# Embedding gather, three-layer compressed interaction network and top MLP

A Trainium2 kernel in raw Bass, and a series of changes to it. Each change is traced through the code, then its result is given.

GpSimd gathers 39 embedding rows per sample, ScalarE lays them out and stores them to DRAM, and the sync queue loads them back per super of four 8-sample blocks into `x_pairs`, `x_scale` and `x_diag`, each double-buffered by parity. VectorE forms pairwise products, TensorE transposes them through `pt_bank` and multiplies them by the layer-0 weights into `x1_bank`. Layer 1 runs in ten field chunks per block through a ring of four PSUM banks, consumed by VectorE into `acc` and by ScalarE into `scaled`, and GpSimd's `folds` adds these into `x2` in six steps. `form_g` contracts `x2` with `x_diag` into `g_bank`, `layer2` reuses that bank once per 16 blocks and once more at the end, and a three-layer MLP closes the kernel. Every order between engines, and between dependent adds on GpSimd, is held by a counted semaphore.

## The inputs

The reference program's inputs, by name, type and shape:

~~~text
dense_ctx: float32 [1024, 16]
ids: int32 [1024, 39]
tbl_0: float32 [12500, 16]
tbl_1: float32 [1000, 16]
tbl_2: float32 [125000, 16]
tbl_3: float32 [125000, 16]
tbl_4: float32 [1250, 16]
tbl_5: float32 [12500, 16]
tbl_6: float32 [1250, 16]
tbl_7: float32 [12500, 16]
tbl_8: float32 [125000, 16]
tbl_9: float32 [1250, 16]
tbl_10: float32 [125000, 16]
tbl_11: float32 [1250, 16]
tbl_12: float32 [1000, 16]
tbl_13: float32 [1000, 16]
tbl_14: float32 [1000, 16]
tbl_15: float32 [1250, 16]
tbl_16: float32 [12500, 16]
tbl_17: float32 [125000, 16]
tbl_18: float32 [12500, 16]
tbl_19: float32 [1000, 16]
tbl_20: float32 [12500, 16]
tbl_21: float32 [1000, 16]
tbl_22: float32 [1000, 16]
tbl_23: float32 [1250, 16]
tbl_24: float32 [12500, 16]
tbl_25: float32 [125000, 16]
tbl_26: float32 [1250, 16]
tbl_27: float32 [12500, 16]
tbl_28: float32 [12500, 16]
tbl_29: float32 [1000, 16]
tbl_30: float32 [1000, 16]
tbl_31: float32 [125000, 16]
tbl_32: float32 [12500, 16]
tbl_33: float32 [1000, 16]
tbl_34: float32 [1250, 16]
tbl_35: float32 [1250, 16]
tbl_36: float32 [1250, 16]
tbl_37: float32 [1000, 16]
tbl_38: float32 [125000, 16]
W_top1: float32 [400, 512]
b_top1: float32 [512]
W_top2: float32 [512, 256]
b_top2: float32 [256]
W_top3: float32 [256, 1]
L0_rec_W0: float32 [128, 1521]
L0_rec_b0: float32 [128]
L0_rec_W1: float32 [128, 4992]
L0_rec_b1: float32 [128]
L0_rec_W2: float32 [128, 4992]
L0_rec_b2: float32 [128]
~~~

## The kernel

This version passes the check below.

~~~python
from contextlib import ExitStack
import concourse.bass as bass
from concourse import mybir
B, F, D, H = 1024, 39, 16, 128
P = 128
BLOCK_B = P // D
BLOCKS = B // BLOCK_B
SUPER = 4
SUPERS = BLOCKS // SUPER
PAIRS = SUPERS // 2
PAIR_BLOCKS = 2 * SUPER
GROUP_B = 128
GROUPS = B // GROUP_B
GROUP_BLOCKS = GROUP_B // BLOCK_B
LAG = 2
BANK = 512
RS = (F + 1) // 2
R_TILE = 3
TILES = -(-RS // R_TILE)
TILE_R = [min(R_TILE, RS - R_TILE * t) for t in range(TILES)]
SLOT_TILES = [[0, 1], [2, 3], [4, 5], [6]]
CHUNK_J = 4
CHUNKS = -(-F // CHUNK_J)
T_BANKS = 4
DVE_CHUNKS = [0, 2, 3, 5, 7, 8]
ACT_CHUNKS = [1, 4, 6, 9]
MACS = CHUNK_J * len(DVE_CHUNKS)
FOLDS = 6
FOLD_READ = [1, 1, 2, 3]
ROW = 60
EXT = F + RS - 1
GC = F + 1
BD_W = BLOCK_B * GC
H1, H2 = 512, 256
ZPAD = LAG * BLOCK_B
GATHER_A = 20
GATHER_B = F - GATHER_A
def chunk_fields(c):
    return min(CHUNK_J, F - CHUNK_J * c)
def wait(engine, semaphore, value):
    if isinstance(value, int) and value <= 0:
        return
    engine.wait_ge(semaphore, value)
def t_consumer(k_local):
    n, c = divmod(k_local, CHUNKS)
    if c in DVE_CHUNKS:
        return "dve", MACS * n + CHUNK_J * (DVE_CHUNKS.index(c) + 1)
    return "act", len(ACT_CHUNKS) * n + ACT_CHUNKS.index(c) + 1
def dlrm_cin_tower(nc, dense_t, ids, tables, w_top1, b_top1, w_top2, b_top2, w_top3,
                   w0_a, w0_b, b0, w1_t, b1, w2_t, b2, out):
    f32, f32r, i32 = mybir.dt.float32, mybir.dt.float32r, mybir.dt.int32
    ALU, ACT = mybir.AluOpType, mybir.ActivationFunctionType
    AX = mybir.AxisListType
    rows_dram = nc.dram_tensor("x0_rows", ((GROUPS + 1) * GROUP_B * D, ROW), f32)[:, :]
    rows_by_block = rows_dram.rearrange("(n p) c -> p n c", p=P)
    rows_by_group = rows_dram.rearrange("(g b d) c -> b g (d c)", b=GROUP_B, d=D)
    ctx = ExitStack()
    with ctx:
        def sb(name, shape, dt=f32):
            return ctx.enter_context(nc.sbuf_tensor(name, shape, dt))
        def sem(name):
            return ctx.enter_context(nc.semaphore(name))
        w1_hi, w1_lo = sb("w1_hi", [P, F * H], f32r), sb("w1_lo", [P, F * H], f32r)
        w2 = sb("w2", [P, F, H])
        w0_hi, w0_lo = sb("w0_hi", [P, TILES, H], f32r), sb("w0_lo", [P, TILES, H], f32r)
        wt1 = sb("wt1", [P, 4, H1])
        wt2 = sb("wt2", [P, 4, H2])
        wt3 = sb("wt3", [P, 2])
        bt1, bt2 = sb("bt1", [P, 4]), sb("bt2", [P, 2])
        b_cin = sb("b_cin", [P, 2])
        b_cin16 = sb("b_cin16", [P, 2])
        acc_start = sb("acc_start", [P, CHUNK_J, H])
        dense = sb("dense", [D, B])
        ident = sb("ident", [P, P])
        ids_all = sb("ids_all", [P, GROUPS + 1, F], i32)
        idx_a, idx_b = sb("idx_a", [P, GATHER_A], i32), sb("idx_b", [P, GATHER_B], i32)
        emb = sb("emb", [P, F, D])
        rows = sb("rows", [P, D, ROW])
        x_pairs = [sb(f"x_pairs{i}", [P, SUPER, EXT]) for i in range(2)]
        x_scale = [sb(f"x_scale{i}", [P, SUPER, F]) for i in range(2)]
        x_diag = [sb(f"x_diag{i}", [P, SUPER, BD_W]) for i in range(2)]
        prod = [sb(f"prod{i}", [P, SUPER, R_TILE * F]) for i in range(2)]
        pt_hi = [sb(f"pt_hi{i}", [P, BANK], f32r) for i in range(2)]
        pt_lo = [sb(f"pt_lo{i}", [P, BANK], f32r) for i in range(2)]
        x1_hi = [sb(f"x1_hi{i}", [P, BANK], f32r) for i in range(2)]
        x1_lo = [sb(f"x1_lo{i}", [P, BANK], f32r) for i in range(2)]
        acc = [sb(f"acc{i}", [P, CHUNK_J, H]) for i in range(2)]
        scaled = [sb(f"scaled{i}", [P, CHUNK_J * H]) for i in range(len(ACT_CHUNKS))]
        fold = sb("fold", [P, CHUNK_J * H])
        x2 = [sb(f"x2_{i}", [P, H]) for i in range(2)]
        g_all = sb("g_all", [P, GC, GROUP_B])
        z0 = sb("z0", [P, B])
        z1, z2 = sb("z1", [P, ZPAD + B]), sb("z2", [P, ZPAD + B])
        h1 = sb("h1", [P, 4, B])
        h2 = sb("h2", [P, 2, B])
        y = sb("y", [1, B])
        W1_PART = F * H // 4
        w1_stage = [h1[:, :, :].rearrange("p a b -> p (a b)")[:, i * W1_PART:(i + 1) * W1_PART]
                    for i in range(3)] + [h2[:, :, :].rearrange("p a b -> p (a b)")[:, 0:W1_PART]]
        w0_stage_a, w0_stage_b = z1[:, 0:TILES * H], z2[:, 0:TILES * H]
        w0_sum = z0[:, 0:TILES * H]
        t_bank = [ctx.enter_context(nc.psum_tensor(f"t_bank{i}", [P, BANK], f32)) for i in range(T_BANKS)]
        pt_bank = [ctx.enter_context(nc.psum_tensor(f"pt_bank{i}", [P, BANK], f32)) for i in range(2)]
        x1_bank = ctx.enter_context(nc.psum_tensor("x1_bank", [P, BANK], f32))
        g_bank = ctx.enter_context(nc.psum_tensor("g_bank", [P, BANK], f32))
        ids_loaded, w0_loaded = sem("ids_loaded"), sem("w0_loaded")
        w1_loaded = sem("w1_loaded")
        bias_loaded, start_loaded = sem("bias_loaded"), sem("start_loaded")
        w2_loaded, top_loaded = sem("w2_loaded"), sem("top_loaded")
        zeroed = sem("zeroed")
        idx_ready = sem("idx_ready")
        gathered_a, gathered_b = sem("gathered_a"), sem("gathered_b")
        rows_made, rows_stored = sem("rows_made"), sem("rows_stored")
        pairs_loaded = [sem("pairs_loaded0"), sem("pairs_loaded1")]
        scale_loaded = [sem("scale_loaded0"), sem("scale_loaded1")]
        diag_loaded = [sem("diag_loaded0"), sem("diag_loaded1")]
        b16_ready = sem("b16_ready")
        w0_summed, w_hi_ready, w_lo_ready = sem("w0_summed"), sem("w_hi_ready"), sem("w_lo_ready")
        prod_ready, tr_ready = sem("prod_ready"), sem("tr_ready")
        hi_ready, lo_ready = sem("hi_ready"), sem("lo_ready")
        l0_done = sem("l0_done")
        x1hi_ready, x1lo_ready, z0_ready = sem("x1hi_ready"), sem("x1lo_ready"), sem("z0_ready")
        t_ready = sem("t_ready")
        mac_done = sem("mac_done")
        scaled_ready = sem("scaled_ready")
        fold_step = sem("fold_step")
        g_ready, g_stored = sem("g_ready"), sem("g_stored")
        z1_stored = sem("z1_stored")
        z2_ready, z2_stored = sem("z2_ready"), sem("z2_stored")
        z0_biased = sem("z0_biased")
        h1_ready, h1_stored = sem("h1_ready"), sem("h1_stored")
        h2_ready, h2_stored = sem("h2_ready"), sem("h2_stored")
        y_ready, y_stored, y_written = sem("y_ready"), sem("y_stored"), sem("y_written")
        block = ctx.enter_context(nc.Block())
        def mlp_bank(i):
            return (t_bank + pt_bank + [x1_bank, g_bank])[i]
        def x_window(buf, t):
            base = buf[:, :, R_TILE * t:R_TILE * t + F]
            (ps, pn), (bs, bn), (js, jn) = base.ap
            return bass.AP(tensor=base.tensor, offset=base.offset,
                           ap=[[ps, pn], [bs, bn], [1, TILE_R[t]], [js, jn]])
        @block.sync
        def _(sp):
            sp.dma_start(ids_all[:, 0:GROUPS, :], ids.rearrange("(g p) f -> p g f", p=P)).then_inc(ids_loaded, 16)
            sp.dma_start(w0_stage_a, w0_a).then_inc(w0_loaded, 16)
            sp.dma_start(w0_stage_b, w0_b).then_inc(w0_loaded, 16)
            sp.dma_start(b_cin[:, 0:1], b0).then_inc(bias_loaded, 16)
            sp.dma_start(b_cin[:, 1:2], b2).then_inc(bias_loaded, 16)
            for i in range(4):
                sp.dma_start(w1_stage[i], w1_t[:, i * W1_PART:(i + 1) * W1_PART]).then_inc(w1_loaded, 16)
            sp.wait_ge(zeroed, 1)
            sp.dma_start(acc_start[:, 0, :], b1.partition_broadcast(P)).then_inc(start_loaded, 16)
            sp.dma_start(w2[:, :, :].rearrange("p j h -> p (j h)"), w2_t).then_inc(w2_loaded, 16)
            def load_pairs(s, par):
                sp.dma_start(x_pairs[par][:, :, :], rows_by_block[:, bass.ds(SUPER * s, SUPER), 1:1 + EXT])\
                  .then_inc(pairs_loaded[par], 16)
            def load_scale(s, par):
                sp.dma_start(x_scale[par][:, :, :], rows_by_block[:, bass.ds(SUPER * s, SUPER), 1:1 + F])\
                  .then_inc(scale_loaded[par], 16)
            def load_diag(s, par):
                for i in reversed(range(BLOCK_B)):
                    r = slice(D * i, D * (i + 1))
                    sp.dma_start(x_diag[par][r, :, GC * i:GC * (i + 1)],
                                 rows_by_block[r, bass.ds(SUPER * s, SUPER), 0:GC])\
                      .then_inc(diag_loaded[par], 16)
            def step(s, par, last):
                wait(sp, g_ready, SUPER * s)
                load_diag(s + 1, 1 - par)
                if last:
                    return
                wait(sp, prod_ready, TILES * (s + 1))
                wait(sp, rows_stored, row_stores(s + 2))
                load_pairs(s + 2, par)
                wait(sp, fold_step, FOLDS * SUPER * (s + 1))
                load_scale(s + 2, par)
            def row_stores(s):
                return 16 * (s // 4 + 1)
            sp.wait_ge(rows_stored, 16)
            sp.wait_ge(zeroed, 4)
            load_pairs(0, 0)
            load_scale(0, 0)
            load_diag(0, 0)
            load_pairs(1, 1)
            load_scale(1, 1)
            step(0, 0, False)
            step(1, 1, False)
            sp.dma_start(wt1[:, 0:3, :], w_top1[0:3 * P, :].rearrange("(t p) n -> p t n", p=P)).then_inc(top_loaded, 16)
            sp.dma_start(wt1[0:D, 3, :], w_top1[3 * P:3 * P + D, :]).then_inc(top_loaded, 16)
            sp.dma_start(wt2[:, :, :], w_top2.rearrange("(t p) n -> p t n", p=P)).then_inc(top_loaded, 16)
            sp.dma_start(wt3[:, :], w_top3).then_inc(top_loaded, 16)
            sp.dma_start(bt1[:, :], b_top1).then_inc(top_loaded, 16)
            sp.dma_start(bt2[:, :], b_top2).then_inc(top_loaded, 16)
            sp.dma_start(dense[:, :], dense_t).then_inc(top_loaded, 16)
            with sp.Fori(0, (SUPERS - 4) // 4) as g:
                for i in range(4):
                    s = 4 * g + 2 + i
                    wait(sp, g_ready, SUPER * s)
                    load_diag(s + 1, 1 - i % 2)
                    wait(sp, prod_ready, TILES * (s + 1))
                    wait(sp, rows_stored, 16 * g + 32)
                    load_pairs(s + 2, i % 2)
                    wait(sp, fold_step, FOLDS * SUPER * (s + 1))
                    load_scale(s + 2, i % 2)
            step(SUPERS - 2, 0, True)
            sp.wait_ge(y_stored, 1)
            sp.dma_start(out, y[:, :]).then_inc(y_written, 16)
            sp.wait_ge(y_written, 16)
        @block.gpsimd
        def _(pool):
            pool.memset(acc_start[:, :, :], 0.0).then_inc(zeroed, 1)
            pool.memset(ids_all[:, GROUPS, :], 0).then_inc(zeroed, 1)
            pool.wait_ge(ids_loaded, 16)
            def take_idx(dst, group, first, n, already):
                wait(pool, rows_made, already)
                pool.tensor_copy(dst[:, :], ids_all[:, bass.ds(group, 1), first:first + n]
                                 .rearrange("p g f -> p (g f)")).then_inc(idx_ready, 1)
            def gather(f):
                idx, at, done = (idx_a, f, gathered_a) if f < GATHER_A else (idx_b, f - GATHER_A, gathered_b)
                pool.indirect_dma_start(out=emb[:, f, :], out_offset=None, in_=tables[f],
                                        in_offset=bass.IndirectOffsetOnAxis(ap=idx[:, at:at + 1], axis=0))\
                    .then_inc(done, 16)
            take_idx(idx_a, 0, 0, GATHER_A, 0)
            take_idx(idx_b, 0, GATHER_A, GATHER_B, 0)
            pool.wait_ge(idx_ready, 2)
            for f in range(F):
                gather(f)
            pool.memset(rows[:, :, 0:1], 1.0)
            pool.memset(rows[:, :, ROW - 1:ROW], 0.0).then_inc(zeroed, 1)
            pool.memset(x_diag[0][:, :, :], 0.0)
            pool.memset(x_diag[1][:, :, :], 0.0).then_inc(zeroed, 1)
            pool.memset(ident[:, :], 0.0).then_inc(zeroed, 1)
            pool.wait_ge(zeroed, 5)
            pool.affine_select(out=ident[:, :], in_=ident[:, :], compare_op=ALU.not_equal, fill=1.0,
                               base=0, pattern=[[-1, P]], channel_multiplier=1).then_inc(zeroed, 1)
            pool.memset(g_all[:, :, 0:ZPAD], 0.0).then_inc(zeroed, 1)
            take_idx(idx_a, 1, 0, GATHER_A, 1)
            pool.wait_ge(idx_ready, 3)
            for f in range(GATHER_A):
                gather(f)
            def folds(n, nb):
                a = acc[nb % 2][:, :, :].rearrange("p c h -> p (c h)")
                s1, s2 = CHUNK_J * H // 2, CHUNK_J * H // 4
                w3 = chunk_fields(ACT_CHUNKS[3]) * H
                wait(pool, scaled_ready, 4 * n + 2)
                wait(pool, fold_step, FOLDS * n)
                pool.tensor_tensor(fold[:, :], scaled[0][:, :], scaled[1][:, :], ALU.add).then_inc(fold_step, 1)
                wait(pool, scaled_ready, 4 * n + 3)
                wait(pool, fold_step, FOLDS * n + 1)
                pool.tensor_tensor(fold[:, :], fold[:, :], scaled[2][:, :], ALU.add).then_inc(fold_step, 1)
                wait(pool, scaled_ready, 4 * n + 4)
                wait(pool, fold_step, FOLDS * n + 2)
                pool.tensor_tensor(fold[:, 0:w3], fold[:, 0:w3], scaled[3][:, 0:w3], ALU.add).then_inc(fold_step, 1)
                wait(pool, mac_done, MACS * (n + 1))
                wait(pool, fold_step, FOLDS * n + 3)
                pool.tensor_tensor(fold[:, :], fold[:, :], a, ALU.add).then_inc(fold_step, 1)
                wait(pool, fold_step, FOLDS * n + 4)
                pool.tensor_tensor(fold[:, 0:s1], fold[:, 0:s1], fold[:, s1:2 * s1], ALU.add).then_inc(fold_step, 1)
                wait(pool, fold_step, FOLDS * n + 5)
                wait(pool, g_ready, n - 1)
                pool.tensor_tensor(x2[nb % 2][:, :], fold[:, 0:s2], fold[:, s2:2 * s2], ALU.add).then_inc(fold_step, 1)
            def pair(p, lot, group):
                fields = {"a": list(range(GATHER_A)), "b": list(range(GATHER_A, F)), None: []}[lot]
                if lot == "a":
                    take_idx(idx_a, group, 0, GATHER_A, group)
                    wait(pool, idx_ready, 2 * group + 1)
                elif lot == "b":
                    take_idx(idx_b, group, GATHER_A, GATHER_B, group)
                    wait(pool, idx_ready, 2 * group + 2)
                for nb in range(PAIR_BLOCKS):
                    folds(PAIR_BLOCKS * p + nb, nb)
                    take = -(-len(fields) // (PAIR_BLOCKS - nb))
                    for f in fields[:take]:
                        gather(f)
                    fields = fields[take:]
            pair(0, "b", 1)
            with pool.Fori(0, GROUPS - 1) as g:
                pair(2 * g + 1, "a", g + 2)
                pair(2 * g + 2, "b", g + 2)
            pair(PAIRS - 1, None, None)
            pool.wait_ge(gathered_a, 16 * GATHER_A * (GROUPS + 1))
            pool.wait_ge(gathered_b, 16 * GATHER_B * (GROUPS + 1))
        @block.scalar
        def _(act):
            def store_rows(g):
                wait(act, gathered_a, 16 * GATHER_A * (g + 1))
                wait(act, gathered_b, 16 * GATHER_B * (g + 1))
                wait(act, rows_stored, 16 * g)
                nc.scalar.copy(rows[:, :, 1:1 + F], emb[:, :, :].rearrange("p f d -> p d f"))
                nc.scalar.copy(rows[:, :, 1 + F:1 + EXT], emb[:, 0:EXT - F, :].rearrange("p f d -> p d f"))\
                    .then_inc(rows_made, 1)
                wait(act, rows_made, g + 1)
                act.dma_start(rows_by_group[:, bass.ds(g, 1), :],
                              rows[:, :, :].rearrange("p d (o c) -> p o (d c)", o=1)).then_inc(rows_stored, 16)
            act.wait_ge(w0_summed, 1)
            nc.scalar.copy(w0_hi[:, :, :].rearrange("p t h -> p (t h)"), w0_sum).then_inc(w_hi_ready, 1)
            act.wait_ge(w1_loaded, 64)
            for i in range(4):
                nc.scalar.copy(w1_hi[:, i * W1_PART:(i + 1) * W1_PART], w1_stage[i]).then_inc(w_hi_ready, 1)
            act.wait_ge(zeroed, 3)
            store_rows(0)
            def tile_hi(u, par, t):
                wait(act, tr_ready, u + 1)
                wait(act, l0_done, u - 1)
                k = TILE_R[t] * F
                nc.scalar.copy(pt_hi[par][0:k, :], pt_bank[par][0:k, :]).then_inc(hi_ready, 1)
            def x1_high(s, par):
                wait(act, l0_done, TILES * (s + 1))
                wait(act, t_ready, CHUNKS * SUPER * (s - 1))
                nc.scalar.activation(x1_hi[par][:, :], x1_bank[:, :], ACT.Identity, bias=b_cin[:, 0:1])\
                    .then_inc(x1hi_ready, 1)
            def scale_chunk(n, nb, a):
                c = ACT_CHUNKS[a]
                par, q = nb // SUPER, nb % SUPER
                wait(act, t_ready, CHUNKS * n + c + 1)
                wait(act, fold_step, FOLDS * (n - 1) + FOLD_READ[a])
                for i in range(chunk_fields(c)):
                    j = CHUNK_J * c + i
                    last = nc.scalar.activation(scaled[a][:, i * H:(i + 1) * H],
                                                t_bank[(CHUNKS * nb + c) % T_BANKS][:, i * H:(i + 1) * H],
                                                ACT.Copy, scale=x_scale[par][:, q, j:j + 1])
                last.then_inc(scaled_ready, 1)
            def store_g(m, slot):
                wait(act, g_ready, m + 1)
                nc.scalar.copy(g_all[:, :, BLOCK_B * slot:BLOCK_B * (slot + 1)],
                               g_bank[:, 0:BD_W].rearrange("p (b c) -> p c b", c=GC)).then_inc(g_stored, 1)
            def pair(p, half, first=False, last=False):
                for nb in range(PAIR_BLOCKS):
                    n, par, q = PAIR_BLOCKS * p + nb, nb // SUPER, nb % SUPER
                    s = 2 * p + par
                    tiles = [] if last and par else SLOT_TILES[q]
                    u0 = TILES * (s + 1)
                    if q == 0:
                        wait(act, scale_loaded[par], 16 * (p + 1))
                    if tiles:
                        tile_hi(u0 + tiles[0], (TILES * (1 - par) + tiles[0]) % 2, tiles[0])
                    scale_chunk(n, nb, 0)
                    if len(tiles) > 1:
                        tile_hi(u0 + tiles[1], (TILES * (1 - par) + tiles[1]) % 2, tiles[1])
                    if q == SUPER - 1 and tiles:
                        x1_high(s + 1, 1 - par)
                    scale_chunk(n, nb, 1)
                    if not (first and nb < LAG):
                        store_g(n - LAG, PAIR_BLOCKS * half + nb)
                    scale_chunk(n, nb, 2)
                    scale_chunk(n, nb, 3)
            def store_z(g, lo, width, stored):
                wait(act, g_stored, stored)
                nc.scalar.copy(z1[:, bass.ds(lo, width)], g_all[:, 0, 0:width]).then_inc(z1_stored, 1)
                wait(act, z2_ready, g + 1)
                nc.scalar.activation(z2[:, bass.ds(lo, width)], g_bank[:, 0:width], ACT.Identity,
                                     bias=b_cin16[:, 1:2]).then_inc(z2_stored, 1)
            act.wait_ge(bias_loaded, 32)
            act.wait_ge(w_lo_ready, 5)
            for t in range(TILES):
                tile_hi(t, t % 2, t)
            x1_high(0, 0)
            act.wait_ge(zeroed, 7)
            act.wait_ge(b16_ready, 1)
            pair(0, 0, first=True)
            store_rows(1)
            with act.Fori(0, GROUPS - 1) as g:
                pair(2 * g + 1, 1)
                store_z(g, GROUP_B * g, GROUP_B, GROUP_BLOCKS * (g + 1) - LAG)
                pair(2 * g + 2, 0)
                store_rows(g + 2)
            pair(PAIRS - 1, 1, last=True)
            store_z(GROUPS - 1, GROUP_B * (GROUPS - 1), GROUP_B, GROUP_BLOCKS * GROUPS - LAG)
            for i in range(LAG):
                store_g(BLOCKS - LAG + i, i)
            store_z(GROUPS, B, ZPAD, BLOCKS)
            act.wait_ge(z0_ready, SUPERS)
            nc.scalar.activation(z0[:, :], z0[:, :], ACT.Identity, bias=b_cin16[:, 0:1]).then_inc(z0_biased, 1)
            act.wait_ge(top_loaded, 16 * 7)
            for i in range(8):
                half, m = divmod(i, 4)
                act.wait_ge(h1_ready, i + 1)
                nc.scalar.activation(h1[:, m, half * BANK:(half + 1) * BANK], mlp_bank(i)[:, :], ACT.Relu,
                                     bias=bt1[:, m:m + 1]).then_inc(h1_stored, 1)
            for i in range(4):
                half, m = divmod(i, 2)
                act.wait_ge(h2_ready, i + 1)
                nc.scalar.activation(h2[:, m, half * BANK:(half + 1) * BANK], mlp_bank(i)[:, :], ACT.Relu,
                                     bias=bt2[:, m:m + 1]).then_inc(h2_stored, 1)
            act.wait_ge(y_ready, 1)
            nc.scalar.copy(y[:, 0:BANK], mlp_bank(4)[0:1, :])
            nc.scalar.copy(y[:, BANK:B], mlp_bank(5)[0:1, :]).then_inc(y_stored, 1)
            act.wait_ge(rows_stored, 16 * (GROUPS + 1))
        @block.vector
        def _(dve):
            dve.wait_ge(bias_loaded, 32)
            nc.vector.tensor_scalar(b_cin16[:, :], b_cin[:, :], float(D), None, ALU.mult).then_inc(b16_ready, 1)
            dve.wait_ge(w0_loaded, 32)
            nc.vector.tensor_tensor(w0_sum, w0_stage_a, w0_stage_b, ALU.add).then_inc(w0_summed, 1)
            dve.wait_ge(w0_summed, 1)
            dve.wait_ge(w_hi_ready, 1)
            nc.vector.tensor_tensor(w0_lo[:, :, :].rearrange("p t h -> p (t h)"), w0_sum,
                                    w0_hi[:, :, :].rearrange("p t h -> p (t h)").bitcast(f32),
                                    ALU.subtract).then_inc(w_lo_ready, 1)
            for i in range(4):
                part = slice(i * W1_PART, (i + 1) * W1_PART)
                dve.wait_ge(w_hi_ready, i + 2)
                nc.vector.tensor_tensor(w1_lo[:, part], w1_stage[i], w1_hi[:, part].bitcast(f32),
                                        ALU.subtract).then_inc(w_lo_ready, 1)
            def product(par, t, u, loads):
                if t == 0:
                    wait(dve, pairs_loaded[par], 16 * loads)
                wait(dve, tr_ready, u - 1)
                r = TILE_R[t]
                a = x_pairs[par][:, :, 0:F].unsqueeze(2).to_broadcast([P, SUPER, r, F])
                upar = (TILES * par + t) % 2
                nc.vector.tensor_tensor(prod[upar][:, :, 0:r * F].rearrange("p q (r j) -> p q r j", r=r),
                                        a, x_window(x_pairs[par], t), ALU.mult).then_inc(prod_ready, 1)
            def tile_lo(u, par, t):
                wait(dve, hi_ready, u + 1)
                wait(dve, l0_done, u - 1)
                k = TILE_R[t] * F
                nc.vector.tensor_tensor(pt_lo[par][0:k, :], pt_bank[par][0:k, :], pt_hi[par][0:k, :].bitcast(f32),
                                        ALU.subtract).then_inc(lo_ready, 1)
            def x1_low(s, par):
                wait(dve, x1hi_ready, s + 1)
                nc.vector.scalar_tensor_tensor(x1_lo[par][:, :], x1_bank[:, :], b_cin[:, 0:1],
                                               x1_hi[par][:, :].bitcast(f32), ALU.add, ALU.subtract)\
                    .then_inc(x1lo_ready, 1)
                nc.vector.tensor_reduce(z0[:, bass.ds(SUPER * BLOCK_B * s, SUPER * BLOCK_B)],
                                        x1_bank[:, :].rearrange("p (b d) -> p b d", d=D), AX.X, ALU.add)\
                    .then_inc(z0_ready, 1)
            def mac_chunk(n, nb, i):
                c = DVE_CHUNKS[i]
                par, q = nb // SUPER, nb % SUPER
                wait(dve, t_ready, CHUNKS * n + c + 1)
                if i == 0:
                    wait(dve, fold_step, FOLDS * (n - 2) + 4)
                for x in range(CHUNK_J):
                    if i:
                        wait(dve, mac_done, MACS * n + CHUNK_J * (i - 1) + x + 1)
                    j = CHUNK_J * c + x
                    nc.vector.scalar_tensor_tensor(acc[nb % 2][:, x, :],
                                                   t_bank[(CHUNKS * nb + c) % T_BANKS][:, x * H:(x + 1) * H],
                                                   x_scale[par][:, q, j:j + 1],
                                                   acc[nb % 2][:, x, :] if i else acc_start[:, x, :],
                                                   ALU.mult, ALU.add).then_inc(mac_done, 1)
            def pair(p, first=False, last=False):
                for nb in range(PAIR_BLOCKS):
                    n, par, q = PAIR_BLOCKS * p + nb, nb // SUPER, nb % SUPER
                    s = 2 * p + par
                    tiles = [] if last and par else SLOT_TILES[q]
                    u0, upar = TILES * (s + 1), TILES * (1 - par)
                    s_next, q_next = (s, q + 1) if q < SUPER - 1 else (s + 1, 0)
                    par_next = par if q < SUPER - 1 else 1 - par
                    next_last = last and (par or q == SUPER - 1)
                    nxt = [] if next_last else SLOT_TILES[q_next]
                    if q == 0:
                        wait(dve, scale_loaded[par], 16 * (p + 1))
                    def make(i):
                        if i < len(nxt):
                            product(1 - par_next, nxt[i], TILES * (s_next + 1) + nxt[i], p + 2)
                    mac_chunk(n, nb, 0)
                    if tiles:
                        tile_lo(u0 + tiles[0], (upar + tiles[0]) % 2, tiles[0])
                    mac_chunk(n, nb, 1)
                    make(0)
                    mac_chunk(n, nb, 2)
                    if len(tiles) > 1:
                        tile_lo(u0 + tiles[1], (upar + tiles[1]) % 2, tiles[1])
                    if q == SUPER - 1 and tiles:
                        x1_low(s + 1, 1 - par)
                    mac_chunk(n, nb, 3)
                    make(1)
                    mac_chunk(n, nb, 4)
                    mac_chunk(n, nb, 5)
            dve.wait_ge(start_loaded, 16)
            product(0, 0, 0, 1)
            product(0, 1, 1, 1)
            for t in range(TILES):
                tile_lo(t, t % 2, t)
                if t + 2 < TILES:
                    product(0, t + 2, t + 2, 1)
                else:
                    product(1, t + 2 - TILES, t + 2, 1)
            x1_low(0, 0)
            pair(0, first=True)
            with dve.Fori(1, PAIRS - 1) as p:
                pair(p)
            pair(PAIRS - 1, last=True)
        @block.tensor
        def _(pe):
            def transpose_tile(u, par, t):
                wait(pe, prod_ready, u + 1)
                wait(pe, lo_ready, u - 1)
                k = TILE_R[t] * F
                for q in range(SUPER):
                    last = nc.tensor.transpose(pt_bank[par][0:k, q * P:(q + 1) * P], prod[par][:, q, 0:k], ident[:, :])
                last.then_inc(tr_ready, 1)
            def layer0_tile(u, par, t, s):
                wait(pe, lo_ready, u + 1)
                if t == 0:
                    wait(pe, z0_ready, s)
                k = TILE_R[t] * F
                terms = [(w0_hi, pt_hi), (w0_lo, pt_hi), (w0_hi, pt_lo)]
                for i, (w, x) in enumerate(terms):
                    last = nc.tensor.matmul(x1_bank[:, :], w[0:k, t, :], x[par][0:k, :],
                                            start=(t == 0 and i == 0), stop=(t == TILES - 1 and i == 2))
                last.then_inc(l0_done, 1)
            def layer1_chunk(n, nb, c):
                par, q = nb // SUPER, nb % SUPER
                k_local = CHUNKS * nb + c
                bank, w = t_bank[k_local % T_BANKS], chunk_fields(c) * H
                free, count = t_consumer((k_local - T_BANKS) % (CHUNKS * PAIR_BLOCKS))
                if k_local >= T_BANKS or not isinstance(n, int) or n >= PAIR_BLOCKS:
                    per_block = MACS if free == "dve" else len(ACT_CHUNKS)
                    base = (n - nb) * per_block - (0 if k_local >= T_BANKS else PAIR_BLOCKS * per_block)
                    wait(pe, mac_done if free == "dve" else scaled_ready, base + count)
                cols, rhs = slice(q * P, (q + 1) * P), slice(CHUNK_J * c * H, CHUNK_J * c * H + w)
                terms = [(x1_hi, w1_hi), (x1_hi, w1_lo), (x1_lo, w1_hi)]
                for i, (x, wt) in enumerate(terms):
                    last = nc.tensor.matmul(bank[:, 0:w], x[par][:, cols], wt[:, rhs], start=(i == 0), stop=(i == 2))
                last.then_inc(t_ready, 1)
            def form_g(m, mb, stored_z):
                par, q = mb // SUPER, mb % SUPER
                wait(pe, fold_step, FOLDS * (m + 1))
                wait(pe, g_stored, m)
                wait(pe, z2_stored, stored_z)
                nc.tensor.matmul(g_bank[:, 0:BD_W], x2[mb % 2][:, :], x_diag[par][:, q, :], start=True, stop=True)\
                    .then_inc(g_ready, 1)
            def pair(p, first=False, last=False, groups_done=0):
                for nb in range(PAIR_BLOCKS):
                    n, par, q = PAIR_BLOCKS * p + nb, nb // SUPER, nb % SUPER
                    s = 2 * p + par
                    tiles = [] if last and par else SLOT_TILES[q]
                    u0, upar = TILES * (s + 1), TILES * (1 - par)
                    if tiles:
                        transpose_tile(u0 + tiles[0], (upar + tiles[0]) % 2, tiles[0])
                    if q == 0:
                        wait(pe, x1lo_ready, s + 1)
                    layer1_chunk(n, nb, 0)
                    layer1_chunk(n, nb, 1)
                    if len(tiles) > 1:
                        transpose_tile(u0 + tiles[1], (upar + tiles[1]) % 2, tiles[1])
                    layer1_chunk(n, nb, 2)
                    layer1_chunk(n, nb, 3)
                    if tiles:
                        layer0_tile(u0 + tiles[0], (upar + tiles[0]) % 2, tiles[0], s + 1)
                    layer1_chunk(n, nb, 4)
                    if not (first and nb < LAG):
                        mb = (nb - LAG) % PAIR_BLOCKS
                        if q == LAG:
                            wait(pe, diag_loaded[par], 16 * BLOCK_B * (p + 1))
                        form_g(n - LAG, mb, groups_done)
                    layer1_chunk(n, nb, 5)
                    if len(tiles) > 1:
                        layer0_tile(u0 + tiles[1], (upar + tiles[1]) % 2, tiles[1], s + 1)
                    for c in range(6, CHUNKS):
                        layer1_chunk(n, nb, c)
            def layer2(stored, width):
                wait(pe, g_stored, stored)
                for j in range(F):
                    last = nc.tensor.matmul(g_bank[:, 0:width], w2[:, j, :], g_all[:, 1 + j, 0:width],
                                            start=(j == 0), stop=(j == F - 1))
                last.then_inc(z2_ready, 1)
            pe.wait_ge(w_lo_ready, 5)
            pe.wait_ge(zeroed, 6)
            transpose_tile(0, 0, 0)
            for t in range(TILES):
                if t + 1 < TILES:
                    transpose_tile(t + 1, (t + 1) % 2, t + 1)
                layer0_tile(t, t % 2, t, 0)
            pe.wait_ge(w2_loaded, 16)
            pair(0, first=True)
            with pe.Fori(0, GROUPS - 1) as g:
                pair(2 * g + 1, groups_done=g)
                layer2(GROUP_BLOCKS * (g + 1) - LAG, GROUP_B)
                pair(2 * g + 2, groups_done=g + 1)
            pair(PAIRS - 1, last=True, groups_done=GROUPS - 1)
            layer2(GROUP_BLOCKS * GROUPS - LAG, GROUP_B)
            for i in range(LAG):
                form_g(BLOCKS - LAG + i, PAIR_BLOCKS - LAG + i, GROUPS)
            layer2(BLOCKS, ZPAD)
            pe.wait_ge(top_loaded, 16 * 7)
            pe.wait_ge(z0_biased, 1)
            pe.wait_ge(z2_stored, GROUPS + 1)
            pe.wait_ge(z1_stored, GROUPS + 1)
            for i in range(8):
                half, m = divmod(i, 4)
                b = slice(half * BANK, (half + 1) * BANK)
                zb = slice(ZPAD + half * BANK, ZPAD + (half + 1) * BANK)
                operands = [(wt1[:, 0, :], z0[:, b]), (wt1[:, 1, :], z1[:, zb]), (wt1[:, 2, :], z2[:, zb]),
                            (wt1[0:D, 3, :], dense[:, b])]
                for x, (w, z) in enumerate(operands):
                    last = nc.tensor.matmul(mlp_bank(i)[:, :], w[:, m * P:(m + 1) * P], z, start=(x == 0), stop=(x == 3))
                last.then_inc(h1_ready, 1)
            for i in range(4):
                half, m = divmod(i, 2)
                b = slice(half * BANK, (half + 1) * BANK)
                pe.wait_ge(h1_stored, max(4 * (half + 1), i + 1))
                for x in range(4):
                    last = nc.tensor.matmul(mlp_bank(i)[:, :], wt2[:, x, m * P:(m + 1) * P], h1[:, x, b],
                                            start=(x == 0), stop=(x == 3))
                last.then_inc(h2_ready, 1)
            for half in range(2):
                pe.wait_ge(h2_stored, 2 * (half + 1))
                pe.wait_ge(h1_stored, 8)
                for x in range(2):
                    last = nc.tensor.matmul(mlp_bank(4 + half)[0:1, :], wt3[:, x:x + 1], h2[:, x, half * BANK:(half + 1) * BANK],
                                            start=(x == 0), stop=(x == 1))
            last.then_inc(y_ready, 1)
def kernel(**inputs):
    import numpy as np
    import concourse.bacc as bacc
    from concourse.bass_utils import run_bass_kernel_spmd
    n_tables = F
    w0 = np.asarray(inputs["L0_rec_W0"]).reshape(H, F, F)
    w0_a = np.zeros((P, TILES, H), w0.dtype)
    w0_b = np.zeros((P, TILES, H), w0.dtype)
    for r in range(RS):
        t, first = r // R_TILE, r % R_TILE * F
        j = np.arange(F)
        w0_a[first:first + F, t] = w0[:, j, (j + r) % F].T
        if r:
            w0_b[first:first + F, t] = w0[:, (j + r) % F, j].T
    def by_k(w):
        return np.ascontiguousarray(np.asarray(w).reshape(H, F, H).transpose(2, 1, 0)).reshape(P, F * H)
    def by_partition(v):
        return np.ascontiguousarray(np.asarray(v).reshape(-1, P).T)
    host = {
        "dense_t": np.ascontiguousarray(np.asarray(inputs["dense_ctx"]).T),
        "ids": np.ascontiguousarray(inputs["ids"]),
        "w_top1": np.asarray(inputs["W_top1"]), "b_top1": by_partition(inputs["b_top1"]),
        "w_top2": np.asarray(inputs["W_top2"]), "b_top2": by_partition(inputs["b_top2"]),
        "w_top3": by_partition(inputs["W_top3"]),
        "w0_a": w0_a.reshape(P, TILES * H), "w0_b": w0_b.reshape(P, TILES * H),
        "b0": np.asarray(inputs["L0_rec_b0"]).reshape(H, 1),
        "w1_t": by_k(inputs["L0_rec_W1"]), "b1": np.asarray(inputs["L0_rec_b1"]),
        "w2_t": by_k(inputs["L0_rec_W2"]), "b2": np.asarray(inputs["L0_rec_b2"]).reshape(H, 1),
    }
    tables = {f"tbl_{i}": np.asarray(inputs[f"tbl_{i}"]) for i in range(n_tables)}
    nc = bacc.Bacc("TRN2", target_bir_lowering=False, num_devices=1)
    def external(name, a):
        return nc.dram_tensor(name, a.shape, mybir.dt.from_np(a.dtype), kind="ExternalInput").ap()
    args = {name: external(name, a) for name, a in host.items()}
    table_args = [external(name, a) for name, a in tables.items()]
    out = nc.dram_tensor("out", (1, B), mybir.dt.float32, kind="ExternalOutput").ap()
    dlrm_cin_tower(nc, tables=table_args, out=out, **args)
    result = run_bass_kernel_spmd(nc, [{**host, **tables}], core_ids=[0])
    return result.results[0]["out"].reshape(B, 1)
~~~

## The check

Each version is built for the chip and then run in the instruction-level simulator with its race detector on. The run must end, and the outputs must be finite and agree with the reference within bounds. A version can fail by a data race (a PSUM bank conflict among them), a semaphore race, a deadlock, NaN or inf, wrong values, a read of memory that it has not written, or a refusal by the build. The simulator fills memory that was never written with NaN and refuses most reads of bytes that still belong to an earlier tile.

## Change 1, to the kernel above

~~~diff
--- before.py
+++ after.py
@@ -21,10 +21,11 @@
 SLOT_TILES = [[0, 1], [2, 3], [4, 5], [6]]
 CHUNK_J = 4
 CHUNKS = -(-F // CHUNK_J)
-T_BANKS = 4
-DVE_CHUNKS = [0, 2, 3, 5, 7, 8]
-ACT_CHUNKS = [1, 4, 6, 9]
-MACS = CHUNK_J * len(DVE_CHUNKS)
+T_BANKS = 5
+DVE_CHUNKS = [0, 2, 4, 6, 8, 9]
+ACT_CHUNKS = [1, 3, 5, 7]
+MACS = F - CHUNK_J * len(ACT_CHUNKS)
+CHAINS = 2
 FOLDS = 6
 FOLD_READ = [1, 1, 2, 3]
 ROW = 60
@@ -35,6 +36,7 @@
 ZPAD = LAG * BLOCK_B
 GATHER_A = 20
 GATHER_B = F - GATHER_A
+ROWS_AT = 1
 def chunk_fields(c):
     return min(CHUNK_J, F - CHUNK_J * c)
 def wait(engine, semaphore, value):
@@ -515,14 +517,15 @@
                 for i, (x, wt) in enumerate(terms):
                     last = nc.tensor.matmul(bank[:, 0:w], x[par][:, cols], wt[:, rhs], start=(i == 0), stop=(i == 2))
                 last.then_inc(t_ready, 1)
-            def form_g(m, mb, stored_z):
+            def form_g(m, mb, stored_z=None):
                 par, q = mb // SUPER, mb % SUPER
                 wait(pe, fold_step, FOLDS * (m + 1))
                 wait(pe, g_stored, m)
-                wait(pe, z2_stored, stored_z)
+                if stored_z is not None:
+                    wait(pe, z2_stored, stored_z)
                 nc.tensor.matmul(g_bank[:, 0:BD_W], x2[mb % 2][:, :], x_diag[par][:, q, :], start=True, stop=True)\
                     .then_inc(g_ready, 1)
-            def pair(p, first=False, last=False, groups_done=0):
+            def pair(p, first=False, last=False, groups_done=None):
                 for nb in range(PAIR_BLOCKS):
                     n, par, q = PAIR_BLOCKS * p + nb, nb // SUPER, nb % SUPER
                     s = 2 * p + par
@@ -545,7 +548,7 @@
                         mb = (nb - LAG) % PAIR_BLOCKS
                         if q == LAG:
                             wait(pe, diag_loaded[par], 16 * BLOCK_B * (p + 1))
-                        form_g(n - LAG, mb, groups_done)
+                        form_g(n - LAG, mb, groups_done if nb == 0 else None)
                     layer1_chunk(n, nb, 5)
                     if len(tiles) > 1:
                         layer0_tile(u0 + tiles[1], (upar + tiles[1]) % 2, tiles[1], s + 1)
@@ -567,13 +570,13 @@
             pe.wait_ge(w2_loaded, 16)
             pair(0, first=True)
             with pe.Fori(0, GROUPS - 1) as g:
-                pair(2 * g + 1, groups_done=g)
+                pair(2 * g + 1)
                 layer2(GROUP_BLOCKS * (g + 1) - LAG, GROUP_B)
                 pair(2 * g + 2, groups_done=g + 1)
-            pair(PAIRS - 1, last=True, groups_done=GROUPS - 1)
+            pair(PAIRS - 1, last=True)
             layer2(GROUP_BLOCKS * GROUPS - LAG, GROUP_B)
             for i in range(LAG):
-                form_g(BLOCKS - LAG + i, PAIR_BLOCKS - LAG + i, GROUPS)
+                form_g(BLOCKS - LAG + i, PAIR_BLOCKS - LAG + i, GROUPS if i == 0 else None)
             layer2(BLOCKS, ZPAD)
             pe.wait_ge(top_loaded, 16 * 7)
             pe.wait_ge(z0_biased, 1)
~~~

The change raises `T_BANKS` from 4 to 5, reassigns the field chunks between `DVE_CHUNKS` and `ACT_CHUNKS`, recomputes `MACS`, adds two constants, and makes the `z2_stored` wait in `form_g` optional. Two things are to be checked: whether `t_bank`, `pt_bank`, `x1_bank` and `g_bank` together fit in PSUM, and whether the steps `mac_chunk` issues for chunk 9 agree with `chunk_fields`, `MACS` and `t_consumer`.

`t_bank` is a list of `T_BANKS` PSUM tensors of shape `[P, BANK]` in f32; `pt_bank` adds two, then come `x1_bank` and `g_bank`. `BANK` is 512, so each tensor takes 512 × 4 = 2,048 bytes per partition. The Trainium skill's page on PSUM gives eight banks of 2 KiB per partition. With `T_BANKS = 5` the kernel asks for 5 + 2 + 1 + 1 = 9. All are entered in one `ExitStack` that stays open to the end. Once `x1_bank` is placed, eight banks are held, and `g_bank` finds none.

Chunk 9 holds 39 − 36 = 3 fields by `chunk_fields`, and `MACS` is 39 − 16 = 23. `mac_chunk` still runs `for x in range(CHUNK_J)`, so a block issues 6 × 4 = 24 steps, and `t_consumer` counts 24 for chunk 9. The last step takes `j = 39`, beyond the 39 columns of `x_scale`. This second fault sits in the vector block, which is traced after the allocations, so the build stops first at `g_bank`.

Verdict: the build refuses it.

Result: the version was refused by the build.

~~~text
AssertionError: ran out of PSUM while allocating tensor g_bank (dt.float32[128, 512])
  line 645, in kernel: dlrm_cin_tower(nc, tables=table_args, out=out, **args)
  line 107, in dlrm_cin_tower: g_bank = ctx.enter_context(nc.psum_tensor("g_bank", [P, BANK], f32))
~~~

## Change 2, to the kernel above

~~~diff
--- before.py
+++ after.py
@@ -519,10 +519,11 @@
                 par, q = mb // SUPER, mb % SUPER
                 wait(pe, fold_step, FOLDS * (m + 1))
                 wait(pe, g_stored, m)
-                wait(pe, z2_stored, stored_z)
+                if stored_z is not None:
+                    wait(pe, z2_stored, stored_z)
                 nc.tensor.matmul(g_bank[:, 0:BD_W], x2[mb % 2][:, :], x_diag[par][:, q, :], start=True, stop=True)\
                     .then_inc(g_ready, 1)
-            def pair(p, first=False, last=False, groups_done=0):
+            def pair(p, first=False, last=False, groups_done=None):
                 for nb in range(PAIR_BLOCKS):
                     n, par, q = PAIR_BLOCKS * p + nb, nb // SUPER, nb % SUPER
                     s = 2 * p + par
@@ -545,7 +546,7 @@
                         mb = (nb - LAG) % PAIR_BLOCKS
                         if q == LAG:
                             wait(pe, diag_loaded[par], 16 * BLOCK_B * (p + 1))
-                        form_g(n - LAG, mb, groups_done)
+                        form_g(n - LAG, mb, groups_done if nb == 0 else None)
                     layer1_chunk(n, nb, 5)
                     if len(tiles) > 1:
                         layer0_tile(u0 + tiles[1], (upar + tiles[1]) % 2, tiles[1], s + 1)
@@ -567,13 +568,13 @@
             pe.wait_ge(w2_loaded, 16)
             pair(0, first=True)
             with pe.Fori(0, GROUPS - 1) as g:
-                pair(2 * g + 1, groups_done=g)
+                pair(2 * g + 1)
                 layer2(GROUP_BLOCKS * (g + 1) - LAG, GROUP_B)
                 pair(2 * g + 2, groups_done=g + 1)
-            pair(PAIRS - 1, last=True, groups_done=GROUPS - 1)
+            pair(PAIRS - 1, last=True)
             layer2(GROUP_BLOCKS * GROUPS - LAG, GROUP_B)
             for i in range(LAG):
-                form_g(BLOCKS - LAG + i, PAIR_BLOCKS - LAG + i, GROUPS)
+                form_g(BLOCKS - LAG + i, PAIR_BLOCKS - LAG + i, GROUPS if i == 0 else None)
             layer2(BLOCKS, ZPAD)
             pe.wait_ge(top_loaded, 16 * 7)
             pe.wait_ge(z0_biased, 1)
~~~

The change makes the `z2_stored` wait in `form_g` optional and keeps it only at block 0 of pairs given `groups_done` and at the first of the tail calls. Two things are to be checked: whether the first `form_g` after each `layer2` waits until `store_z` has read `g_bank`, and whether every `form_g` called with `None` is ordered after the last read of `g_bank`.

Each `layer2` writes `g_bank`, and `store_z(g, ...)` reads it into `z2` and makes increment g + 1 of `z2_stored`. In the loop, `layer2` is followed by `pair(2 * g + 2, groups_done=g + 1)`, whose block 0 passes g + 1 to `form_g`; that matmul waits until `store_z(g, ...)` has read the bank. The eighth `layer2` follows `pair(PAIRS - 1, last=True)`, and the tail's first `form_g` passes `GROUPS` = 8, the count after `store_z(GROUPS - 1, ...)`. The ninth `layer2` has no `form_g` behind it.

Pairs 0 and 1 run before any `layer2`. Blocks 1 to 7 of `pair(2 * g + 2)`, the odd pair after it and the second tail call all follow a call that waited, with no `layer2` between. The Trainium skill's page on PSUM states that matmuls start and complete in program order, so these come later. Their remaining reader is `store_g`, and `wait(pe, g_stored, m)` still holds each `form_g(m)` until `store_g` of block m − 1 has completed.

Verdict: it passes the check.

Result: the version passed the check.

## Change 3, to the kernel above

This one passes the check and is taken as given; later changes start from it.

~~~diff
--- before.py
+++ after.py
@@ -446,7 +446,7 @@
                     tiles = [] if last and par else SLOT_TILES[q]
                     u0, upar = TILES * (s + 1), TILES * (1 - par)
                     s_next, q_next = (s, q + 1) if q < SUPER - 1 else (s + 1, 0)
-                    par_next = par if q < SUPER - 1 else 1 - par
+                    par_next = (s_next - 2 * p) % 2 if isinstance(p, int) else (par + (q == SUPER - 1)) % 2
                     next_last = last and (par or q == SUPER - 1)
                     nxt = [] if next_last else SLOT_TILES[q_next]
                     if q == 0:
~~~

## Change 4, on top of change 3

~~~diff
--- before.py
+++ after.py
@@ -242,7 +242,6 @@
                 s1, s2 = CHUNK_J * H // 2, CHUNK_J * H // 4
                 w3 = chunk_fields(ACT_CHUNKS[3]) * H
                 wait(pool, scaled_ready, 4 * n + 2)
-                wait(pool, fold_step, FOLDS * n)
                 pool.tensor_tensor(fold[:, :], scaled[0][:, :], scaled[1][:, :], ALU.add).then_inc(fold_step, 1)
                 wait(pool, scaled_ready, 4 * n + 3)
                 wait(pool, fold_step, FOLDS * n + 1)
@@ -519,10 +518,11 @@
                 par, q = mb // SUPER, mb % SUPER
                 wait(pe, fold_step, FOLDS * (m + 1))
                 wait(pe, g_stored, m)
-                wait(pe, z2_stored, stored_z)
+                if stored_z is not None:
+                    wait(pe, z2_stored, stored_z)
                 nc.tensor.matmul(g_bank[:, 0:BD_W], x2[mb % 2][:, :], x_diag[par][:, q, :], start=True, stop=True)\
                     .then_inc(g_ready, 1)
-            def pair(p, first=False, last=False, groups_done=0):
+            def pair(p, first=False, last=False, groups_done=None):
                 for nb in range(PAIR_BLOCKS):
                     n, par, q = PAIR_BLOCKS * p + nb, nb // SUPER, nb % SUPER
                     s = 2 * p + par
~~~

The change removes the `fold_step` wait ahead of the first add in `folds`, makes the `z2_stored` wait in `form_g` optional, and defaults `groups_done` to `None`. Two things are to be checked: whether the first write of `fold` in a block is ordered after the previous block's last access to `fold`, and whether each `form_g` that follows a `layer2` still waits on `z2_stored`.

The sixth add of block n − 1 reads `fold[:, 0:s2]` and `fold[:, s2:2 * s2]` and brings `fold_step` to 6n. The first add of block n overwrites all of `fold` and now waits only for `scaled_ready` at 4n + 2. For n = 1 that is 6, made by ScalarE's second chunk of block 1. `scale_chunk` had waited for `FOLDS * (n - 1) + FOLD_READ[a]`, which is 1 for the first two chunks. GpSimd's own last wait on `fold_step` was for 5, ahead of the sixth add. Step 6 is therefore covered by no wait, and the write of `fold` is unordered against that read: a data race for the check's detector. By the Trainium skill's GPSIMD reference each core finishes its share of one instruction before the next, and both adds use the same partitions, so the hazard which that page names, between different cores, does not arise here.

In the tensor block only `pair(0, first=True)` takes `None`, before any `layer2`. The other pairs pass `g`, `g + 1` or `GROUPS - 1`, and the tail passes `GROUPS`, so that place holds.

Verdict: it fails with a data race.

Result: the version failed with a data race.

~~~text
RaceCondition: Single-core race (core 0)
WRITE(fold) without proper synchronization with prior op READ(fold) which is Pool instruction #83, but this WRITE is only synchronized with Pool instructions through #82.
Prior Instruction I-594 :  PL TensorTensor wait:S[fold_step]>=5 out=[dt.float32@x2_0_set:[[128, 128], [1, 128]]] in=[dt.float32@fold_set:[[512, 128], [1, 128]], dt.float32@fold_set+128:[[512, 128], [1, 128]]] op=AluOpType.add  update:S[fold_step]++1
Current Instruction I-605 :  PL TensorTensor wait:S[scaled_ready]>=6 out=[dt.float32@fold_set:[[512, 128], [1, 512]]] in=[dt.float32@scaled0_set:[[512, 128], [1, 512]], dt.float32@scaled1_set:[[512, 128], [1, 512]]] op=AluOpType.add  update:S[fold_step]++1
~~~
